# A change to a kernel

A Trainium2 kernel in raw Bass. Each change is traced through the code before it is run; then its result is given, and at the end why.

## The inputs

From the reference program:

~~~python
kernel_name = 'mk_adaln_d1_jaxref_r8_660649'
_drawn_inputs = setup_inputs
def setup_inputs(seed: int=0):
    np.random.seed(seed)
    _w = jnp.asarray
    def _L0_attn_setup():
        import jax, jax.numpy as jnp
        import numpy as np
        B, L, C = (4, 128, 128)
        H = 8
        D = C // H
        MAX_SAMPLES = 32
        HALF_S = MAX_SAMPLES // 2
        S = 2 * HALF_S + 1
        K = 64
        MAX_FREQ = 16.0
        MIN_FREQ = 1.0
        def _silu(v):
            return v * jax.nn.sigmoid(v)
        key = jax.random.key(seed)
        ks = jax.random.split(key, 6)
        x = jax.random.normal(ks[0], (B, L, C), dtype=jnp.float32)
        wave_w = jax.random.normal(ks[1], (2 * H, C), dtype=jnp.float32) * 0.02
        wave_b = jnp.zeros((2 * H,), dtype=jnp.float32)
        kernel_w = jax.random.normal(ks[2], (H * K, C), dtype=jnp.float32) * (0.1 / np.sqrt(C))
        kernel_b = jnp.zeros((H * K,), dtype=jnp.float32)
        out_w = jax.random.normal(ks[3], (C, C), dtype=jnp.float32) * (0.1 / np.sqrt(C))
        return {'x': x, 'wave_w': wave_w, 'wave_b': wave_b, 'kernel_w': kernel_w, 'kernel_b': kernel_b, 'out_w': out_w}
    _L0_attn_in = _L0_attn_setup()
    def _L0_ffn_setup():
        import jax, jax.numpy as jnp
        import numpy as np
        TOP_K = 2
        key = jax.random.key(seed)
        ks = jax.random.split(key, 5)
        B, S, H, E = (2, 128, 128, 8)
        return {'hidden_states': jax.random.normal(ks[0], (B, S, H), dtype=jnp.float32), 'router_w': jax.random.normal(ks[1], (E, H), dtype=jnp.float32) * 0.02, 'router_b': jax.random.normal(ks[2], (E,), dtype=jnp.float32) * 0.02, 'expert_w': jax.random.normal(ks[3], (E, H, H), dtype=jnp.float32) * 0.02, 'expert_b': jax.random.normal(ks[4], (E, H), dtype=jnp.float32) * 0.02}
    _L0_ffn_in = _L0_ffn_setup()
    _L0_c = _w((lambda *s: np.random.randn(*s).astype(np.float32) * 0.05)(16, 128))
    _L0_wmod = _w((lambda *s: np.random.randn(*s).astype(np.float32) * 0.05)(128, 6 * 128) * 128 ** (-0.5))
    _d = {'L0_attn_x': _L0_attn_in['x'], 'L0_attn_wave_w': _L0_attn_in['wave_w'], 'L0_attn_wave_b': _L0_attn_in['wave_b'], 'L0_attn_kernel_w': _L0_attn_in['kernel_w'], 'L0_attn_kernel_b': _L0_attn_in['kernel_b'], 'L0_attn_out_w': _L0_attn_in['out_w'], 'L0_ffn_router_w': _L0_ffn_in['router_w'], 'L0_ffn_router_b': _L0_ffn_in['router_b'], 'L0_ffn_expert_w': _L0_ffn_in['expert_w'], 'L0_ffn_expert_b': _L0_ffn_in['expert_b'], 'L0_c': _L0_c, 'L0_wmod': _L0_wmod}
    _x0 = _d['L0_attn_x']
    _d['L0_attn_x'] = jax.random.normal(jax.random.fold_in(jax.random.key(seed), 1), (16, 256, 128), dtype=_x0.dtype)
    del _x0
    return _d
def setup_inputs(seed=0):
    import zlib
    import numpy as np
    out = dict(_drawn_inputs(seed))
    spreads = {'L0_attn_wave_b': (0.0, 0.8), 'L0_attn_kernel_b': (0.0, 0.8)}
    factors = {'L0_attn_wave_w': 8.0,
     'L0_attn_kernel_w': 8.0,
     'L0_attn_out_w': 8.0,
     'L0_ffn_router_b': 2.758,
     'L0_ffn_expert_b': 8.0}
    for name, (base, spread) in spreads.items():
        noise = np.random.default_rng([zlib.crc32(name.encode()), seed]).standard_normal(out[name].shape)
        drawn = base * np.exp(spread * noise) if base else spread * noise
        out[name] = jnp.asarray(drawn.astype(out[name].dtype))
    for name, factor in factors.items():
        out[name] = (out[name] * factor).astype(out[name].dtype)
    return out
~~~

## The kernel

This version passes the check below. Parts that the changes do not touch are left out, as marked.

~~~python
from contextlib import ExitStack
import numpy as np
import concourse.bass as bass
from concourse import mybir
ALU = mybir.AluOpType
ACT = mybir.ActivationFunctionType
AX = mybir.AxisListType
F32 = mybir.dt.float32
BF16 = mybir.dt.bfloat16
I16 = mybir.dt.int16
P = 128
B, L, C = 16, 256, 128
LT = L // P
H, D = 8, 16
S, HALF = 33, 16
E = 8
EM = E - 1
EPS = 1e-5
NP = 3
NW = H * S
HG = 3
NG = -(-H // HG)
UNITS = ((0, 1),) + tuple((i, 2) for i in range(1, B - 1, 2)) + ((B - 1, 1),)
NU = len(UNITS)
BT = 2 * LT
BLK = 6
NB = -(-L // BLK)
SHIFT = 28
STAGES = ((5, 0, 9), (4, 12, 45), (3, 4, 50), (2, 0, 46), (1, 0, 44), (0, 0, 43))
NGRID = 50
WIDE = 64
ROWS = H + 1
RW = ROWS * S
MW = NB * BLK
OVER = MW - L
AW = MW + OVER
END, FAR = 19, 10
FREQ_MID, FREQ_T = 8.5, 7.5
PHASE = 16.0
ROUND = 12582912.0
def constants():
# ... lines 42 to 51 left out
    c["ends"] = np.broadcast_to(np.tile(ends, BT).reshape(1, -1), (P, BT * 2 * END)).astype(np.float32)
    p = np.arange(P, dtype=np.float32)
    c["lcol"] = np.stack([P + p if bt % LT else L - 1 - p for bt in range(BT)], axis=1)
    c["erow"] = np.broadcast_to(np.tile(np.arange(E, dtype=np.float32), NP), (P, NP * E)).copy()
# ... lines 56 to 59 left out
PACKS = {
# ... lines 61 to 68 left out
def build(nc, t):
    ctx = ExitStack()
    with ctx:
        def sb(name, shape, dt=F32):
            return ctx.enter_context(nc.sbuf_tensor(name, shape, dt))
        def bank(name):
            return ctx.enter_context(nc.psum_tensor(name, [P, 512], F32))
        def sem(name):
            return ctx.enter_context(nc.semaphore(name))
# ... lines 78 to 108 left out
        mu1 = sb("mu1", [P, BT]); nm1 = sb("nm1", [P, BT])
        xn1 = sb("xn1", [P, BT, C])
        hT = sb("hT", [P, BT * P])
        hs = [sb(f"hs{i}", [P, BT, H, 2 * D]) for i in range(2)]
        T = [sb(f"T{i}", [P, BT, ROWS, WIDE]) for i in range(2)]
# ... lines 114 to 122 left out
        AT = sb("AT", [P, BT, H, AW])
        A = [sb(f"A{i}", [P, LT, H, L]) for i in range(2)]
# ... lines 125 to 128 left out
        mu2 = sb("mu2", [P, BT]); nm2 = sb("nm2", [P, BT])
        xn2 = sb("xn2", [P, BT, C])
# ... lines 131 to 138 left out
        scratch = nc.dram_tensor("mask_rows", (2, EM, BT * P), BF16, kind="Internal").ap()
# ... lines 140 to 154 left out
        a_sum1 = sem("a_sum1"); a_mu1 = sem("a_mu1"); a_sq1 = sem("a_sq1"); g_ve1 = sem("g_ve1"); g_rs1 = sem("g_rs1"); a_xn1 = sem("a_xn1")
        v_bs2 = sem("v_bs2"); v_mv2 = sem("v_mv2"); v_ve2 = sem("v_ve2")
        a_mu2 = sem("a_mu2"); a_sq2 = sem("a_sq2"); g_ve2 = sem("g_ve2"); g_rs2 = sem("g_rs2"); a_xn2 = sem("a_xn2")
        v_we = sem("v_we"); g_nm1 = sem("g_nm1"); g_nm2 = sem("g_nm2")
        t_xT = sem("t_xT"); a_hT = sem("a_hT"); t_hb = sem("t_hb"); a_hs = sem("a_hs")
        t_row = sem("t_row"); a_row = sem("a_row"); a_th = sem("a_th")
        v_sum = sem("v_sum"); v_f = sem("v_f"); v_fp = sem("v_fp"); v_inv = sem("v_inv"); v_lin = sem("v_lin"); a_u = sem("a_u"); a_uR = sem("a_uR")
# ... lines 162 to 167 left out
        t_x2T = sem("t_x2T"); a_h2T = sem("a_h2T"); t_lg = sem("t_lg"); v_lg = sem("v_lg")
        v_top = sem("v_top"); v_topi = sem("v_topi"); v_hit = sem("v_hit");
        t_mk = sem("t_mk"); a_mk = sem("a_mk"); t_mb = sem("t_mb"); v_hm = sem("v_hm")
        t_gb = sem("t_gb"); a_gb = sem("a_gb"); v_own = sem("v_own"); t_px = sem("t_px"); v_acc = sem("v_acc"); v_fin = sem("v_fin"); g_sum = sem("g_sum"); g_out = sem("g_out")
        t_moe = sem("t_moe"); a_moe = sem("a_moe"); t_out = sem("t_out"); v_out = sem("v_out")
        block = ctx.enter_context(nc.Block())
        N_ZERO = 5
        LAST = NU - 1
        LATE = NU - 2
        EARLY = 2
        def spread(ap, shape, axis):
            return ap.unsqueeze(axis).to_broadcast(shape)
        def run(i, lag, stage, *args):
            if 0 <= i + lag < NU:
                stage(i + lag, *args)
        def second(i, lag, stage, *args):
            if 0 <= i + lag < NU and UNITS[i + lag][1] == 2:
                stage(i + lag, *args)
        def before(n):
            return UNITS[n][0] if n < NU else B
        def tiles(n):
            return LT * UNITS[n][1]
        def of_x(n):
            return x[:, LT * before(n):LT * before(n) + tiles(n), :]
        def rows_of(name, n):
            i0, ni = UNITS[n]
            return t[name][i0:i0 + ni].rearrange("b (t p) c -> p (b t) c", p=P)
        def h2T_of(n):
            return h2L if n == LAST else h2T
        def mkT_of(n):
            return mkL if n == LAST else mkT
        def four_banks(k):
            return (pT[0], pT[1], pR[0], pR[1])[k % 4]
        LATE_TILES = [(n, bt) for n in (LATE, LAST) for bt in range(tiles(n))]
        NQ = len(LATE_TILES)
        def late_x(q):
            n, bt = LATE_TILES[q]
            return of_x(n)[:, bt, :]
        def late_gate(q):
            n, bt = LATE_TILES[q]
            return gbr[:, before(n) - before(LATE) + bt // LT, :]
        def scale_of(k, n, b):
            return modT[:, k, before(n) + b:before(n) + b + 1]
        def start_of(n, bt, rows):
            if bt % LT == 0:
                return T[n % 2][:, bt, rows, SHIFT + S - 1:SHIFT - 1:-1]
            return T[n % 2][:, bt, rows, SHIFT:SHIFT + S]
        def cells_of(bt):
            return AT[:, bt, :, MW - 1::-1] if bt % LT == 0 else AT[:, bt, :, OVER:AW]
        @block.sync
        def _(sp):
            def load_x(n):
                sp.dma_start(of_x(n), rows_of("x", n)).then_inc(d_x[n], 16)
            load_x(0)
            sp.dma_start(packs["first"][:, :], t["first"]).then_inc(d_first, 16)
            sp.dma_start(proj[:, 0:NW + H], t["proj"][:, 0:NW + H]).then_inc(d_proj, 16)
            sp.dma_start(proj[:, NW + H:NW + 2 * H], t["proj"][:, NW + 32:NW + 40]).then_inc(d_proj, 16)
            load_x(1)
            sp.dma_start(packs["early"][:, :], t["early"]).then_inc(d_early, 16)
            sp.dma_start(bits[:, :, :], t["bits"].rearrange("p (k j) -> p k j", j=NGRID)).then_inc(d_bits, 16)
            sp.dma_start(packs["experts"][:, :], t["experts"]).then_inc(d_exp, 16)
            sp.wait_ge(a_hT, 1)
            load_x(2)
            sp.dma_start(packs["late"][:, :], t["late"]).then_inc(d_late, 16)
            sp.dma_start(rb[:, :], t["rb"].rearrange("(a e) -> a e", a=1).to_broadcast([P, E])).then_inc(d_late, 16)
            for n in range(3, NU):
                load_x(n)
            def masks(n):
                if n >= LATE:
                    return
                w = tiles(n) * P
                sp.wait_ge(a_mk, n + 1)
                if n >= 2:
                    sp.wait_ge(d_mkb[n % 2], 16 * (n // 2))
                sp.dma_start(scratch[n % 2][:, 0:w], mkT[0:EM, 0:w]).then_inc(d_mk, 16)
                sp.wait_ge(d_mk, 16 * (n + 1))
                if n >= 2:
                    sp.wait_ge(v_hm, before(n - 1))
                sp.dma_start(mkb[n % 2][:, :, 0:w], spread(scratch[n % 2][:, 0:w], [P, EM, w], 0)).then_inc(d_mkb[n % 2], 16)
            def store(n):
                if n < LATE:
                    sp.wait_ge(v_out, n + 1)
                else:
                    sp.wait_ge(g_out, NQ - 1 if n == LAST else tiles(LATE))
                    if n == LAST:
                        sp.wait_ge(v_fin, 3)
                sp.dma_start(rows_of("out", n), of_x(n)).then_inc(d_out, 16)
            for i in range(-2, NU + 2):
                run(i, -1, masks)
                run(i, -2, store)
            sp.wait_ge(d_out, 16 * NU)
        @block.gpsimd
        def _(pool):
            nc.gpsimd.memset(mhalf[:, :], -0.5).then_inc(g_zero, 1)
            nc.gpsimd.memset(proj[:, NW + 2 * H:RW], 0.0).then_inc(g_zero, 1)
            nc.gpsimd.memset(kbl[:, NW + 2 * H:RW], 0.0).then_inc(g_zero, 1)
            for i in range(2):
                nc.gpsimd.memset(hs[i][:, :, :, :], 0.0).then_inc(g_zero, 1)
            pool.wait_ge(g_zero, 1)
            def variance(w, sq, ve, done, count):
                nc.gpsimd.tensor_scalar(ve[:, 0:w], sq[:, 0:w], 1.0 / C, EPS, ALU.mult, ALU.add).then_inc(done, 1)
                pool.wait_ge(done, count)
            def rstd(n, ve, rs, out, mu, nm, last):
                w = tiles(n)
                nc.gpsimd.tensor_tensor(rs[:, 0:w], ve[:, 0:w], mhalf[:, 0:w], ALU.pow).then_inc(out, 1)
                pool.wait_ge(out, n + 1)
                nc.gpsimd.tensor_tensor(nm[:, 0:w], mu[:, 0:w], rs[:, 0:w], ALU.mult).then_inc(last, 1)
            def rstd1(n):
                if n > 0:
                    pool.wait_ge(a_xn1, n)
                if n < EARLY:
                    pool.wait_ge(v_ve1, n + 1)
                else:
                    pool.wait_ge(a_sq1, n - EARLY + 1)
                    variance(tiles(n), sq1, ve1, g_ve1, n - EARLY + 1)
                rstd(n, ve1, rs1, g_rs1, mu1, nm1, g_nm1)
            def rstd2(n):
                if n > 0:
                    pool.wait_ge(a_xn2, n)
                if n < LATE:
                    pool.wait_ge(a_sq2, n + 1)
                    variance(tiles(n), sq2, ve2, g_ve2, n + 1)
                else:
                    pool.wait_ge(v_ve2, n - LATE + 1)
                rstd(n, ve2, rs2, g_rs2, mu2, nm2, g_nm2)
            for i in range(-2, NU + 2):
                run(i, -1, rstd2)
                run(i, 2, rstd1)
            for q in range(NQ - 1):
                pool.wait_ge(v_acc, E * (q + 1))
                if q == 0:
                    pool.wait_ge(a_gb, 1)
                nc.gpsimd.tensor_tensor(acc[:, q, 0, :], acc[:, q, 0, :], acc[:, q, 1, :], ALU.add).then_inc(g_sum, 1)
                pool.wait_ge(g_sum, 2 * q + 1)
                nc.gpsimd.tensor_tensor(acc[:, q, 0, :], acc[:, q, 0, :], late_gate(q), ALU.mult).then_inc(g_sum, 1)
                pool.wait_ge(g_sum, 2 * q + 2)
                nc.gpsimd.tensor_tensor(late_x(q), acc[:, q, 0, :], late_x(q), ALU.add).then_inc(g_out, 1)
        @block.scalar
        def _(act):
# ... lines 307 to 312 left out
            act.dma_start(wmod[:, 2 * C:6 * C], t["wmod"][:, 2 * C:6 * C]).then_inc(d_wmod[1], 16)
            def squares(n, junk, total, mu, meant, count, sq, done):
                w = tiles(n)
                nc.scalar.activation(mu[:, 0:w], total[:, 0:w], ACT.Copy, scale=-1.0 / C).then_inc(meant, 1)
                act.wait_ge(meant, count)
                for bt in range(w):
                    ins = nc.scalar.activation(junk[:, bt, :], of_x(n)[:, bt, :], ACT.Square, bias=mu[:, bt:bt + 1],
                                               accum_out=sq[:, bt:bt + 1])
                ins.then_inc(done, 1)
            def sums1(n):
                if n < EARLY:
                    return
                act.wait_ge(d_x[n], 16)
                act.wait_ge(t_xT, n)
                act.wait_ge(g_nm1, n)
                for bt in range(tiles(n)):
                    ins = nc.scalar.activation(xn1[:, bt, :], of_x(n)[:, bt, :], ACT.Copy, accum_out=sum1[:, bt:bt + 1])
                ins.then_inc(a_sum1, 1)
            def squares1(n):
                if n < EARLY:
                    return
                act.wait_ge(a_sum1, n - EARLY + 1)
                squares(n, xn1, sum1, mu1, a_mu1, n - EARLY + 1, sq1, a_sq1)
            def stats2(n):
                act.wait_ge(v_x2, n + 1)
                if n > 0:
                    act.wait_ge(t_x2T, n)
                    act.wait_ge(g_nm2, n)
                squares(n, xn2, sum2, mu2, a_mu2, n + 1, sq2, a_sq2)
            def clear(bt):
                nc.scalar.activation(T[1][:, bt, :, :], spread(warm[:, 0:WIDE], [P, ROWS, WIDE], 1), ACT.Copy).then_inc(a_zero, 1)
            def normal(n, ready, xn, rs, nm, done):
                act.wait_ge(ready, n + 1)
                for bt in range(tiles(n)):
                    ins = nc.scalar.activation(xn[:, bt, :], of_x(n)[:, bt, :], ACT.Identity,
                                               bias=nm[:, bt:bt + 1], scale=rs[:, bt:bt + 1])
                ins.then_inc(done, 1)
            def norm1(n):
                act.wait_ge(d_x[n], 16)
                if n > 0:
                    act.wait_ge(t_xT, n)
                normal(n, g_nm1, xn1, rs1, nm1, a_xn1)
            def norm2(n):
                if n >= LATE:
                    act.wait_ge(t_x2T, n)
                normal(n, g_nm2, xn2, rs2, nm2, a_xn2)
            def front_hT(n):
                if n == 0:
                    act.wait_ge(v_modT, 2)
                act.wait_ge(t_xT, n + 1)
                if n > 0:
                    act.wait_ge(t_row, LT * before(n))
                    act.wait_ge(t_hb, n)
                for b in range(UNITS[n][1]):
                    nc.scalar.activation(hT[:, b * L:(b + 1) * L], pX[:, b * L:(b + 1) * L], ACT.Identity,
                                         bias=scale_of(0, n, b), scale=scale_of(1, n, b)).then_inc(a_hT, 1)
            def front_row(n, *own):
                for bt in (q for q in own if q < tiles(n)):
                    g = LT * before(n) + bt
# ... lines 372 to 421 left out
            def front_fall(n):
                w = tiles(n)
                act.wait_ge(a_abs, BLK * (n + 1))
                nc.scalar.activation(c[:, 0:w, :], c[:, 0:w, :], ACT.Relu, bias=1.0, scale=-1.0).then_inc(a_c, 1)
            def mid_A(n, b, halves=(0, 1)):
                img = before(n) + b
                if n > 0:
                    act.wait_ge(t_ao, before(n - 1) + min(b, UNITS[n - 1][1] - 1) + 1)
                for m in halves:
                    for j in range(H // 2):
                        k = 4 * m + j
                        act.wait_ge(t_A, 8 * img + k + 1)
                        nc.scalar.activation(A[b][:, m, 2 * j:2 * j + 2, :].rearrange("p h l -> p (h l)"), four_banks(k)[:, :],
                                             ACT.Copy).then_inc(a_A, 1)
# ... lines 436 to 441 left out
            def mid_y(n):
                w = tiles(n) * P
                act.wait_ge(t_y, n + 1)
                if n > 0:
                    act.wait_ge(t_g, n)
                nc.scalar.activation(y[:, 0:w], pY[:, 0:w], ACT.Silu).then_inc(a_y, 1)
            def mid_gate(n):
                if n == 0:
                    act.wait_ge(v_gate, 3)
                act.wait_ge(a_y, n + 1)
                for b in range(UNITS[n][1]):
                    nc.scalar.activation(y[:, b * L:(b + 1) * L], y[:, b * L:(b + 1) * L], ACT.Copy,
                                         scale=scale_of(2, n, b)).then_inc(a_g, 1)
            def back_h2T(n):
                act.wait_ge(t_x2T, n + 1)
                if n == 0:
                    act.wait_ge(v_modT, 4)
                if n > 0 and n != LAST:
                    act.wait_ge(v_hm, before(n))
                    act.wait_ge(t_lg, n)
                for b in range(UNITS[n][1]):
                    nc.scalar.activation(h2T_of(n)[:, b * L:(b + 1) * L], pX[:, b * L:(b + 1) * L], ACT.Identity,
                                         bias=scale_of(3, n, b), scale=scale_of(4, n, b)).then_inc(a_h2T, 1)
            def back_mk(n):
                w = tiles(n) * P
                act.wait_ge(t_mk, n + 1)
                if 0 < n < LAST:
                    act.wait_ge(t_moe, before(n))
                    act.wait_ge(d_mk, 16 * n)
                nc.scalar.activation(mkT_of(n)[:, 0:w], pL[0:NP * E, 0:w], ACT.Copy).then_inc(a_mk, 1)
            def back_moe(n):
                if n > 0:
                    act.wait_ge(t_out, n)
                act.wait_ge(t_moe, before(n + 1))
                for b in range(UNITS[n][1]):
                    nc.scalar.activation(moeT[:, b * L:(b + 1) * L], pE[:, b * L:(b + 1) * L], ACT.Copy,
                                         scale=scale_of(5, n, b)).then_inc(a_moe, 1)
            def gate_rows():
                act.wait_ge(t_gb, 1)
                nc.scalar.activation(gbr[:, :, :].rearrange("p b c -> p (b c)"), pX[:, 0:3 * C], ACT.Copy).then_inc(a_gb, 1)
            for i in range(-2, LAST):
# ... lines 483 to 500 left out
                if i == -1:
                    clear(3)
                    act.wait_ge(d_first, 16)
                    nc.scalar.activation(ident16[:, :], ident, ACT.Copy).then_inc(a_id, 1)
                run(i, -1, stats2)
                if i >= 0:
# ... lines 507 to 524 left out
            front_fall(LAST)
            mid_y(LATE)
            mid_gate(LATE)
            gate_rows()
            mid_A(LAST, 0)
            norm2(LATE)
            mid_ao(LAST)
            back_h2T(LATE)
            mid_y(LAST)
            mid_gate(LAST)
            back_mk(LATE)
            back_moe(LATE - 1)
            norm2(LAST)
            back_h2T(LAST)
            back_mk(LAST)
        @block.vector
        def _(dve):
            def parts_of(x_, rest, parts, done):
                nc.vector.tensor_copy(parts[:, 0, :], x_).then_inc(done, 1)
                dve.wait_ge(done, 1)
                nc.vector.tensor_tensor(rest, x_, parts[:, 0, :], ALU.subtract).then_inc(done, 1)
                dve.wait_ge(done, 2)
                nc.vector.tensor_copy(parts[:, 1, :], rest).then_inc(done, 1)
                dve.wait_ge(done, 3)
                nc.vector.tensor_tensor(parts[:, 2, :], rest, parts[:, 1, :], ALU.subtract).then_inc(done, 1)
            def on_partitions(parts, sums_, out, of_part, done):
                dve.wait_ge(done, 4)
                nc.vector.tensor_scalar(sums_[:, 0, :], parts[:, 0, :], of_part[:, 0:1], None, ALU.mult).then_inc(done, 1)
                dve.wait_ge(done, 5)
                nc.vector.scalar_tensor_tensor(sums_[:, 1, :], parts[:, 1, :], of_part[:, 1:2], sums_[:, 0, :],
                                               ALU.mult, ALU.add).then_inc(done, 1)
                dve.wait_ge(done, 6)
                nc.vector.scalar_tensor_tensor(out, parts[:, 2, :], of_part[:, 2:3], sums_[:, 1, :],
                                               ALU.mult, ALU.add).then_inc(done, 1)
            def start():
                nc.vector.memset(warm[:, :], 0.0).then_inc(v_zero, 1)
                nc.vector.memset(one[:, :], 1.0).then_inc(v_zero, 1)
                nc.vector.memset(T[0][:, :, :, :], 0.0).then_inc(v_zero, 1)
            def projection_parts():
                dve.wait_ge(d_kb, 32)
                dve.wait_ge(g_zero, 3)
                parts_of(kbl[:, :], kbr[:, :], kbs, v_kbp)
            def projection_rows():
                dve.wait_ge(d_first, 16)
                on_partitions(kbs, kbt, kbp[:, :], ident[0:NP, 0:NP], v_kbp)
            def expert_parts():
                dve.wait_ge(d_exp, 16)
                parts_of(eb, ebr[:, :], ebs, v_ebp)
                on_partitions(ebs, ebt, ebp[:, :], pmask, v_ebp)
# ... lines 574 to 579 left out
            def modulation(part):
# ... lines 581 to 584 left out
                dve.wait_ge(v_modT, 2 * part + 1)
                nc.vector.tensor_scalar(modT[:, 3 * part + 1, :], modT[:, 3 * part + 1, :], 1.0, None, ALU.add).then_inc(v_modT, 1)
            def gates():
                gate = modT[:, 2:6:3, :]
                dve.wait_ge(v_modT, 3)
                nc.vector.tensor_scalar(gsT[:, :, :], gate, 0.0, 2.0, ALU.is_ge, ALU.mult)
                nc.vector.scalar_tensor_tensor(gaT[:, :, :], gate, -1.0, gate, ALU.mult, ALU.max).then_inc(v_gate, 1)
                dve.wait_ge(v_gate, 1)
                nc.vector.tensor_scalar(gaT[:, :, :], gaT[:, :, :], 0.25, None, ALU.max).then_inc(v_gate, 1)
                dve.wait_ge(v_gate, 2)
                nc.vector.scalar_tensor_tensor(gate, gsT[:, :, :], -1.0, gaT[:, :, :], ALU.add, ALU.mult).then_inc(v_gate, 1)
            def stats1(n):
                w = tiles(n)
# ... lines 598 to 604 left out
                ins.then_inc(v_mv1, 1)
                dve.wait_ge(v_mv1, n + 1)
                if n > 0:
                    dve.wait_ge(g_nm1, n)
                nc.vector.tensor_scalar(mu1[:, 0:w], mv1[:, 0:w, 0], -1.0, None, ALU.mult)
                nc.vector.tensor_scalar(ve1[:, 0:w], mv1[:, 0:w, 1], EPS, None, ALU.add).then_inc(v_ve1, 1)
            def stats2(n):
                w = tiles(n)
                dve.wait_ge(v_x2, n + 1)
                for bt in range(w):
                    ins = nc.vector.bn_stats(st2[:, bt, :], of_x(n)[:, bt, :])
                ins.then_inc(v_bs2, 1)
                dve.wait_ge(v_bs2, n - LATE + 1)
                for bt in range(w):
                    ins = nc.vector.bn_aggr(mv2[:, bt, :], st2[:, bt, :])
                ins.then_inc(v_mv2, 1)
                dve.wait_ge(v_mv2, n - LATE + 1)
                dve.wait_ge(g_nm2, n)
                nc.vector.tensor_scalar(mu2[:, 0:w], mv2[:, 0:w, 0], -1.0, None, ALU.mult)
                nc.vector.tensor_scalar(ve2[:, 0:w], mv2[:, 0:w, 1], EPS, None, ALU.add).then_inc(v_ve2, 1)
            def line(n):
                w = tiles(n)
                dve.wait_ge(a_th, n + 1)
                if n == 0:
                    dve.wait_ge(d_early, 16)
                nc.vector.tensor_reduce(sums[:, 0:w, :], th[:, 0:w, :, :], AX.X, ALU.add).then_inc(v_sum, 1)
                dve.wait_ge(v_sum, n + 1)
                nc.vector.tensor_scalar(f[:, 0:w], sums[:, 0:w, 0], FREQ_T / H, FREQ_MID, ALU.mult, ALU.add).then_inc(v_f, 1)
                nc.vector.scalar_tensor_tensor(lp[:, 0:w], sums[:, 0:w, 1], PHASE / H, lcol[:, 0:w], ALU.mult,
                                               ALU.add).then_inc(v_fp, 1)
                dve.wait_ge(v_f, n + 1)
                nc.vector.reciprocal(invf[:, 0:w], f[:, 0:w]).then_inc(v_inv, 1)
                dve.wait_ge(v_fp, n + 1)
                nc.vector.tensor_scalar(lpe[:, 0:w, 0], lp[:, 0:w], -1.0, 1.0, ALU.mult, ALU.add)
                nc.vector.tensor_scalar(lpe[:, 0:w, 1], lp[:, 0:w], 2.0 - L, None, ALU.add).then_inc(v_lpe, 1)
                dve.wait_ge(v_inv, n + 1)
                nc.vector.scalar_tensor_tensor(nlf[:, 0:w], lp[:, 0:w], -1.0, invf[:, 0:w], ALU.mult, ALU.mult).then_inc(v_lin, 1)
                nc.vector.tensor_tensor(fe[:, 0:w, :], spread(f[:, 0:w], [P, w, 2 * END], 2), ends[:, 0:w, :],
                                        ALU.mult).then_inc(v_fe, 1)
            def both(n):
                return fe[:, 0:tiles(n), :].rearrange("p a (e s) -> p a e s", e=2)
# ... lines 646 to 651 left out
            def ends_of(n):
                dve.wait_ge(v_pe, n + 1)
                nc.vector.tensor_scalar(kap[:, 0:tiles(n), :, :], both(n), 0.0, 1.0, ALU.max, ALU.min).then_inc(v_kap, 1)
            def places(n):
                w = tiles(n)
                dve.wait_ge(a_uR, n + 1)
                nc.vector.scalar_tensor_tensor(eI[:, 0:w, :], uR[:, 0:w, :], ROUND, jcol[:, 0:w, :], ALU.subtract,
                                               ALU.add).then_inc(v_eI, 1)
            def moves(n):
                nc.vector.tensor_scalar(sc[:, 0:tiles(n), :], uR[:, 0:tiles(n), 0:NB], ROUND, -float(HALF), ALU.subtract,
                                        ALU.max).then_inc(v_sc, 1)
# ... lines 663 to 670 left out
            def offset(n):
                w = tiles(n)
                dve.wait_ge(v_sc, n + 1)
                nc.vector.scalar_tensor_tensor(sf[:, 0:w, :], sc[:, 0:w, :], float(HALF), u[:, 0:w, 0:NB],
                                               ALU.min, ALU.subtract).then_inc(v_sf, 1)
# ... lines 676 to 724 left out
            def set_ends(n, b):
                dve.wait_ge(v_mult, LT * (before(n) + b + 1))
                dve.wait_ge(v_endw, 2 * (n + 1))
                nc.vector.tensor_copy(AT[:, 2 * b:2 * b + 2, :, OVER:AW:L - 1],
                                      endw[:, 2 * b:2 * b + 2, :, :].rearrange("p t e h -> p t h e")).then_inc(v_end, 1)
            def residual(n):
                dve.wait_ge(t_g, n + 1)
                if n > 0:
                    dve.wait_ge(a_mu2, min(n, LATE))
                for bt in range(tiles(n)):
                    ins = nc.vector.scalar_tensor_tensor(of_x(n)[:, bt, :], pY[:, bt * C:(bt + 1) * C], 1.0, of_x(n)[:, bt, :],
                                                         ALU.mult, ALU.add, accum_out=sum2[:, bt:bt + 1])
                ins.then_inc(v_x2, 1)
            def route(n):
                logits(n)
                best(n)
                hits(n)
# ... lines 742 to 762 left out
            def masked(n, b):
# ... lines 764 to 768 left out
                nc.vector.tensor_tensor(hm[b][:, :, :], mkb[n % 2][:, :, b * L:(b + 1) * L],
                                        spread(h2T[:, b * L:(b + 1) * L], [P, EM, L], 1),
                                        ALU.mult).then_inc(v_hm, 1)
            def total(n):
                dve.wait_ge(t_out, n + 1)
                nc.vector.tensor_tensor(of_x(n), pE[:, 0:tiles(n) * C].rearrange("p (a c) -> p a c", c=C),
                                        of_x(n),
                                        ALU.add).then_inc(v_out, 1)
            def owners(n):
                w = tiles(n)
                dve.wait_ge(v_hit, n + 1)
                nc.vector.tensor_tensor(own_of(n), hit[:, 0:w, 0, 0:E], hit[:, 0:w, 1, 0:E], ALU.add).then_inc(v_own, 1)
            def own_of(n):
                return own[:, 0:tiles(n), :] if n == LATE else ownL[:, :, :]
            def late_sum(q):
                n, bt = LATE_TILES[q]
                dve.wait_ge(v_own, n - LATE + 1)
                for k in range(E):
                    if k % 4 == 0:
                        dve.wait_ge(t_px, 2 * q + k // 4 + 1)
                    src = four_banks(2 * q + k // 4)[:, (k % 4) * C:(k % 4 + 1) * C]
                    half = acc[:, q, k % 2, :]
                    if k < 2:
                        ins = nc.vector.tensor_scalar(half, src, own_of(n)[:, bt, k:k + 1], None, ALU.mult)
                    else:
                        dve.wait_ge(v_acc, E * q + k - 1)
                        ins = nc.vector.scalar_tensor_tensor(half, src, 1.0 if k == EM else own_of(n)[:, bt, k:k + 1], half,
                                                             ALU.mult, ALU.add)
                    ins.then_inc(v_acc, 1)
            def late_total(q):
                dve.wait_ge(v_acc, E * (q + 1))
                dve.wait_ge(a_gb, 1)
                nc.vector.tensor_tensor(acc[:, q, 0, :], acc[:, q, 0, :], acc[:, q, 1, :], ALU.add).then_inc(v_fin, 1)
                dve.wait_ge(v_fin, 1)
                nc.vector.tensor_tensor(acc[:, q, 0, :], acc[:, q, 0, :], late_gate(q), ALU.mult).then_inc(v_fin, 1)
                dve.wait_ge(v_fin, 2)
                nc.vector.tensor_tensor(late_x(q), acc[:, q, 0, :], late_x(q), ALU.add).then_inc(v_fin, 1)
            start()
            stats1(0)
# ... lines 808 to 859 left out
            stats2(LATE)
            dve.wait_ge(g_rs2, LATE + 1)
            masked(LATE - 1, 1)
            route(LATE)
            owners(LATE)
            residual(LAST)
            stats2(LAST)
            late_sum(0)
            total(LATE - 1)
            late_sum(1)
            late_sum(2)
            route(LAST)
            owners(LAST)
# ... lines 873 to 876 left out
        def _(pe):
            mm = nc.tensor.matmul
            def warm_up(count, bank=pE):
                for _ in range(count):
                    mm(bank[:, :], warm[:, 0:P], warm[:, :], start=True, stop=True)
# ... lines 882 to 884 left out
            def modulation(part, ks):
                pe.wait_ge(d_wmod[part], 16)
                for k in ks:
                    ins = mm(pL[:, k * B:(k + 1) * B], wmod[:, k * C:(k + 1) * C], scT[:, :], start=True, stop=True)
                ins.then_inc(t_mod, 1)
# ... lines 890 to 919 left out
            def front_hb(n):
                pe.wait_ge(a_hT, before(n + 1))
                for bt in range(tiles(n)):
                    ins = nc.tensor.transpose(pX[:, bt * P:(bt + 1) * P], hT[:, bt * P:(bt + 1) * P], ident)
                ins.then_inc(t_hb, 1)
            def mid_A(n, b, m):
                img = before(n) + b
                if m == 0:
                    pe.wait_ge(v_end, img + 1)
                for j in range(H // 2):
                    k = 4 * m + j
                    if 8 * img + k >= 4:
                        pe.wait_ge(a_A, 8 * img + k - 3)
                    if j == 2:
                        pe.wait_ge(a_row, LT * before(min(n + 2, NU)))
                    for a in range(2):
                        for i in range(LT):
                            c0 = (2 * a + i) * P
                            ins = nc.tensor.transpose(four_banks(k)[:, c0:c0 + P],
                                                      AT[:, 2 * b + i, 2 * j + a, OVER + m * P:OVER + (m + 1) * P], ident)
                    ins.then_inc(t_A, 1)
# ... lines 941 to 954 left out
            def mid_y(n):
                w = tiles(n) * P
                if n == 0:
                    pe.wait_ge(d_late, 32)
                pe.wait_ge(a_ao, n + 1)
                mm(pY[:, 0:w], owT, aoT[:, 0:w], start=True, stop=True).then_inc(t_y, 1)
            def mid_gate(n):
                pe.wait_ge(a_g, before(n + 1))
                for bt in range(tiles(n)):
                    ins = nc.tensor.transpose(pY[:, bt * C:(bt + 1) * C], y[:, bt * P:(bt + 1) * P], ident)
                ins.then_inc(t_g, 1)
            def back_x2T(n):
                pe.wait_ge(a_xn2, n + 1)
                if n == LATE:
                    pe.wait_ge(a_gb, 1)
                pe.wait_ge(a_hs, min(n + 3, NU))
                if n > 0:
                    pe.wait_ge(a_h2T, before(n))
                for bt in range(tiles(n)):
                    ins = nc.tensor.transpose(pX[:, bt * P:(bt + 1) * P], xn2[:, bt, :], ident)
                ins.then_inc(t_x2T, 1)
            def back_logits(n):
                if n == 0:
                    pe.wait_ge(d_late, 32)
                    pe.wait_ge(v_modT, 3)
                pe.wait_ge(a_h2T, before(n + 1))
                if n > 0:
                    pe.wait_ge(a_mk, n)
                for bt in range(tiles(n)):
                    ins = mm(pL[:, bt * E:(bt + 1) * E], h2T_of(n)[:, bt * P:(bt + 1) * P], rwT, start=True, stop=True)
                ins.then_inc(t_lg, 1)
            def back_mk(n):
                pe.wait_ge(v_hit, n + 1)
                if n == 0:
                    pe.wait_ge(a_id, 1)
                for bt in range(tiles(n)):
                    for k in range(2):
                        ins = mm(pL[0:NP * E, bt * P:(bt + 1) * P], hit[:, bt, k, :], ident16[:, :],
                                 start=(k == 0), stop=(k == 1))
                ins.then_inc(t_mk, 1)
            def gate_rows():
                pe.wait_ge(a_h2T, before(LATE))
                for b in range(3):
                    ins = nc.tensor.transpose(pX[:, b * C:(b + 1) * C],
                                              modT[:, 5, before(LATE) + b:before(LATE) + b + 1].to_broadcast([P, P]), ident)
                ins.then_inc(t_gb, 1)
            def late_rows(q, half):
                n, bt = LATE_TILES[q]
                if q >= 2:
                    pe.wait_ge(v_acc, E * (q - 2) + 4 * half + 4)
                dst = four_banks(2 * q + half)
                rows = slice(bt * P, (bt + 1) * P)
                ins = mm(dst[:, :], h2T_of(n)[:, rows], weT[:, 4 * half:4 * half + 4, :].rearrange("p e c -> p (e c)"),
                         start=True, stop=(half == 0))
                if half == 1:
                    pe.wait_ge(a_mk, n + 1)
                    ins = mm(dst[:, 3 * C:4 * C], mkT_of(n)[:, rows], ebp[:, :], start=False, stop=True)
                ins.then_inc(t_px, 1)
            def back_experts(n, b, own=range(EM)):
                img = before(n) + b
                if own[0] == 0:
# ... lines 1016 to 1023 left out
            def back_plain(n):
                if n == 0:
                    pe.wait_ge(v_ebp, 7)
                    pe.wait_ge(v_we, 2)
                if n > 0:
                    pe.wait_ge(v_out, n)
# ... lines 1030 to 1033 left out
            def back_out(n):
                pe.wait_ge(a_moe, before(n + 1))
                for bt in range(tiles(n)):
                    ins = nc.tensor.transpose(pE[:, bt * P:(bt + 1) * P], moeT[:, bt * P:(bt + 1) * P], ident)
                ins.then_inc(t_out, 1)
            for i in range(-2, LAST):
                second(i, -1, mid_A, 1, 0)
                run(i, 1, front_xT)
                second(i, -1, mid_A, 1, 1)
                second(i, -1, mid_attend, 1, 0)
                second(i, -1, mid_attend, 1, 1)
                run(i, 1, front_row, 0)
                run(i, -1, mid_y)
                run(i, 1, front_row, 1)
                run(i, -1, mid_gate)
                run(i, 1, front_row, 2, 3)
                if i == -1:
                    modulation(1, range(2, 6))
# ... lines 1052 to 1098 left out
            back_mk(LATE)
            late_rows(0, 0)
            late_rows(0, 1)
            back_out(LATE - 1)
            late_rows(1, 0)
            late_rows(1, 1)
            back_x2T(LAST)
            late_rows(2, 0)
            late_rows(2, 1)
            back_logits(LAST)
            late_rows(3, 0)
            back_mk(LAST)
            late_rows(3, 1)
            for q in range(4, NQ):
                late_rows(q, 0)
                late_rows(q, 1)
def kernel(L0_attn_x, L0_attn_wave_w, L0_attn_wave_b, L0_attn_kernel_w, L0_attn_kernel_b, L0_attn_out_w,
           L0_ffn_router_w, L0_ffn_router_b, L0_ffn_expert_w, L0_ffn_expert_b, L0_c, L0_wmod):
    import concourse.bacc as bacc
    from concourse.bass_utils import run_bass_kernel_spmd
    a = lambda x: np.ascontiguousarray(np.asarray(x))
    K = L0_attn_kernel_w.shape[0] // H
    arrays = constants()
    arrays["x"] = a(L0_attn_x)
    arrays["kwl"] = a(np.asarray(L0_attn_kernel_w).reshape(H, K, C)[:, :S].transpose(2, 0, 1)).reshape(C, NW)
    kb = np.zeros(NG * HG * S, np.float32)
    kb[:NW] = np.asarray(L0_attn_kernel_b).reshape(H, K)[:, :S].reshape(NW)
    arrays["kb"] = kb.reshape(NG, HG * S).T
    arrays["kbl"] = a(np.asarray(L0_attn_kernel_b).reshape(H, K)[:, :S].reshape(1, NW))
    arrays["wvT"], arrays["wvb"] = np.zeros((C, 40), np.float32), np.zeros((40, 1), np.float32)
    for r0, r1 in ((0, 0), (32, H)):
        arrays["wvT"][:, r0:r0 + H] = np.asarray(L0_attn_wave_w)[r1:r1 + H].T
        arrays["wvb"][r0:r0 + H, 0] = np.asarray(L0_attn_wave_b)[r1:r1 + H]
    arrays["owT"] = a(np.asarray(L0_attn_out_w).T)
    arrays["rwT"] = a(np.asarray(L0_ffn_router_w).T)
    arrays["rb"] = a(L0_ffn_router_b)
    arrays["weT"] = a(np.asarray(L0_ffn_expert_w).transpose(2, 0, 1))
    arrays["eb"] = a(np.tile(np.asarray(L0_ffn_expert_b), (NP, 1)))
    arrays["cT"] = a(np.asarray(L0_c).T)
    arrays["wmod"] = a(L0_wmod)
    for pack, (rows, columns) in PACKS.items():
        arrays[pack] = np.concatenate([np.reshape(arrays.pop(n), (rows, width)) for n, width in columns], axis=1)
    nc = bacc.Bacc("TRN2", target_bir_lowering=False, num_devices=1)
    t, feed = {}, {}
    for name, v in arrays.items():
        v = a(v)
        feed[f"in_{name}"] = v
        t[name] = nc.dram_tensor(f"in_{name}", v.shape, mybir.dt.from_np(v.dtype), kind="ExternalInput").ap()
    t["mod"] = nc.dram_tensor("mod_rows", (B, 6, C), F32, kind="Internal").ap()
    t["weights"] = nc.dram_tensor("weights", (NW, L), F32, kind="Internal").ap()
    t["out"] = nc.dram_tensor("out_0", (B, L, C), F32, kind="ExternalOutput").ap()
    build(nc, t)
    r = run_bass_kernel_spmd(nc, [feed], core_ids=[0])
    return r.results[0]["out_0"]
~~~

## The check

Each version is built for the chip and then run in the instruction-level simulator with its race detector on. The run must end, and the outputs must be finite and agree with the reference within bounds. A version can fail by a data race, a semaphore race, a deadlock, NaN or inf, wrong values, a read of memory that it has not written, or a refusal by the build. The simulator fills memory that was never written with NaN and refuses most reads of bytes that still belong to an earlier tile. The race detector takes semaphore waits and drains, with what follows from them, as order. Queue order serves between TensorE's matmuls and transposes, except in the row-tile case below; on another engine it does not order a compute instruction's write after an earlier compute instruction's read, whatever the distance. It also counts as data races, when nothing orders them, two engines on one PSUM bank and 32-partition quadrant, reads included; two matmuls from different row tiles of one tiling mode into one bank and quadrant; and two Pool instructions in which different Q7 cores both read or both write the same 16 partitions, the cores being counted from each operand's start partition. A wait on an engine's compute instruction covers its earlier compute instructions. Most reads of SBUF or PSUM bytes last written under another tensor's name are refused, padding included.

## Change 1, to the kernel above

~~~diff
--- before.py
+++ after.py
@@ -155,7 +155,7 @@
         a_sum1 = sem("a_sum1"); a_mu1 = sem("a_mu1"); a_sq1 = sem("a_sq1"); g_ve1 = sem("g_ve1"); g_rs1 = sem("g_rs1"); a_xn1 = sem("a_xn1")
         v_bs2 = sem("v_bs2"); v_mv2 = sem("v_mv2"); v_ve2 = sem("v_ve2")
         a_mu2 = sem("a_mu2"); a_sq2 = sem("a_sq2"); g_ve2 = sem("g_ve2"); g_rs2 = sem("g_rs2"); a_xn2 = sem("a_xn2")
-        v_we = sem("v_we"); g_nm1 = sem("g_nm1"); g_nm2 = sem("g_nm2")
+        v_we = sem("v_we"); a_nm1 = sem("a_nm1"); a_nm2 = sem("a_nm2")
         t_xT = sem("t_xT"); a_hT = sem("a_hT"); t_hb = sem("t_hb"); a_hs = sem("a_hs")
         t_row = sem("t_row"); a_row = sem("a_row"); a_th = sem("a_th")
         v_sum = sem("v_sum"); v_f = sem("v_f"); v_fp = sem("v_fp"); v_inv = sem("v_inv"); v_lin = sem("v_lin"); a_u = sem("a_u"); a_uR = sem("a_uR")
@@ -168,7 +168,7 @@
         t_x2T = sem("t_x2T"); a_h2T = sem("a_h2T"); t_lg = sem("t_lg"); v_lg = sem("v_lg")
         v_top = sem("v_top"); v_topi = sem("v_topi"); v_hit = sem("v_hit");
         t_mk = sem("t_mk"); a_mk = sem("a_mk"); t_mb = sem("t_mb"); v_hm = sem("v_hm")
-        t_gb = sem("t_gb"); a_gb = sem("a_gb"); v_own = sem("v_own"); t_px = sem("t_px"); v_acc = sem("v_acc"); v_fin = sem("v_fin"); g_sum = sem("g_sum"); g_out = sem("g_out")
+        t_gb = sem("t_gb"); a_gb = sem("a_gb"); v_own = sem("v_own"); t_px = sem("t_px"); a_acc = sem("a_acc"); v_acc = sem("v_acc"); v_fin = sem("v_fin"); g_sum = sem("g_sum"); g_out = sem("g_out")
         t_moe = sem("t_moe"); a_moe = sem("a_moe"); t_out = sem("t_out"); v_out = sem("v_out")
         block = ctx.enter_context(nc.Block())
         N_ZERO = 5
@@ -200,6 +200,9 @@
             return (pT[0], pT[1], pR[0], pR[1])[k % 4]
         LATE_TILES = [(n, bt) for n in (LATE, LAST) for bt in range(tiles(n))]
         NQ = len(LATE_TILES)
+        ED = E - 2
+        def own_of(n):
+            return own[:, 0:tiles(n), :] if n == LATE else ownL[:, :, :]
         def late_x(q):
             n, bt = LATE_TILES[q]
             return of_x(n)[:, bt, :]
@@ -267,11 +270,9 @@
             def variance(w, sq, ve, done, count):
                 nc.gpsimd.tensor_scalar(ve[:, 0:w], sq[:, 0:w], 1.0 / C, EPS, ALU.mult, ALU.add).then_inc(done, 1)
                 pool.wait_ge(done, count)
-            def rstd(n, ve, rs, out, mu, nm, last):
+            def rstd(n, ve, rs, out):
                 w = tiles(n)
                 nc.gpsimd.tensor_tensor(rs[:, 0:w], ve[:, 0:w], mhalf[:, 0:w], ALU.pow).then_inc(out, 1)
-                pool.wait_ge(out, n + 1)
-                nc.gpsimd.tensor_tensor(nm[:, 0:w], mu[:, 0:w], rs[:, 0:w], ALU.mult).then_inc(last, 1)
             def rstd1(n):
                 if n > 0:
                     pool.wait_ge(a_xn1, n)
@@ -280,7 +281,7 @@
                 else:
                     pool.wait_ge(a_sq1, n - EARLY + 1)
                     variance(tiles(n), sq1, ve1, g_ve1, n - EARLY + 1)
-                rstd(n, ve1, rs1, g_rs1, mu1, nm1, g_nm1)
+                rstd(n, ve1, rs1, g_rs1)
             def rstd2(n):
                 if n > 0:
                     pool.wait_ge(a_xn2, n)
@@ -289,12 +290,12 @@
                     variance(tiles(n), sq2, ve2, g_ve2, n + 1)
                 else:
                     pool.wait_ge(v_ve2, n - LATE + 1)
-                rstd(n, ve2, rs2, g_rs2, mu2, nm2, g_nm2)
+                rstd(n, ve2, rs2, g_rs2)
             for i in range(-2, NU + 2):
                 run(i, -1, rstd2)
                 run(i, 2, rstd1)
             for q in range(NQ - 1):
-                pool.wait_ge(v_acc, E * (q + 1))
+                pool.wait_ge(v_acc, ED * (q + 1))
                 if q == 0:
                     pool.wait_ge(a_gb, 1)
                 nc.gpsimd.tensor_tensor(acc[:, q, 0, :], acc[:, q, 0, :], acc[:, q, 1, :], ALU.add).then_inc(g_sum, 1)
@@ -324,7 +325,7 @@
                     return
                 act.wait_ge(d_x[n], 16)
                 act.wait_ge(t_xT, n)
-                act.wait_ge(g_nm1, n)
+                act.wait_ge(a_nm1, n)
                 for bt in range(tiles(n)):
                     ins = nc.scalar.activation(xn1[:, bt, :], of_x(n)[:, bt, :], ACT.Copy, accum_out=sum1[:, bt:bt + 1])
                 ins.then_inc(a_sum1, 1)
@@ -337,12 +338,16 @@
                 act.wait_ge(v_x2, n + 1)
                 if n > 0:
                     act.wait_ge(t_x2T, n)
-                    act.wait_ge(g_nm2, n)
+                    act.wait_ge(a_nm2, n)
                 squares(n, xn2, sum2, mu2, a_mu2, n + 1, sq2, a_sq2)
             def clear(bt):
                 nc.scalar.activation(T[1][:, bt, :, :], spread(warm[:, 0:WIDE], [P, ROWS, WIDE], 1), ACT.Copy).then_inc(a_zero, 1)
-            def normal(n, ready, xn, rs, nm, done):
+            def normal(n, ready, xn, rs, mu, nm, minus, done):
                 act.wait_ge(ready, n + 1)
+                for bt in range(tiles(n)):
+                    ins = nc.scalar.activation(nm[:, bt:bt + 1], mu[:, bt:bt + 1], ACT.Copy, scale=rs[:, bt:bt + 1])
+                ins.then_inc(minus, 1)
+                act.wait_ge(minus, n + 1)
                 for bt in range(tiles(n)):
                     ins = nc.scalar.activation(xn[:, bt, :], of_x(n)[:, bt, :], ACT.Identity,
                                                bias=nm[:, bt:bt + 1], scale=rs[:, bt:bt + 1])
@@ -351,11 +356,11 @@
                 act.wait_ge(d_x[n], 16)
                 if n > 0:
                     act.wait_ge(t_xT, n)
-                normal(n, g_nm1, xn1, rs1, nm1, a_xn1)
+                normal(n, g_rs1, xn1, rs1, mu1, nm1, a_nm1, a_xn1)
             def norm2(n):
                 if n >= LATE:
                     act.wait_ge(t_x2T, n)
-                normal(n, g_nm2, xn2, rs2, nm2, a_xn2)
+                normal(n, g_rs2, xn2, rs2, mu2, nm2, a_nm2, a_xn2)
             def front_hT(n):
                 if n == 0:
                     act.wait_ge(v_modT, 2)
@@ -525,6 +530,13 @@
             front_fall(LAST)
             mid_y(LATE)
             mid_gate(LATE)
+            def late_first(q):
+                n, bt = LATE_TILES[q]
+                act.wait_ge(v_own, n - LATE + 1)
+                act.wait_ge(t_px, 2 * q + 1)
+                for k in range(2):
+                    nc.scalar.activation(acc[:, q, k, :], four_banks(2 * q)[:, k * C:(k + 1) * C], ACT.Copy,
+                                         scale=own_of(n)[:, bt, k:k + 1]).then_inc(a_acc, 1)
             gate_rows()
             mid_A(LAST, 0)
             norm2(LATE)
@@ -533,10 +545,16 @@
             mid_y(LAST)
             mid_gate(LAST)
             back_mk(LATE)
+            late_first(0)
             back_moe(LATE - 1)
             norm2(LAST)
+            late_first(1)
             back_h2T(LAST)
+            late_first(2)
+            late_first(3)
             back_mk(LAST)
+            late_first(4)
+            late_first(5)
         @block.vector
         def _(dve):
             def parts_of(x_, rest, parts, done):
@@ -605,7 +623,7 @@
                 ins.then_inc(v_mv1, 1)
                 dve.wait_ge(v_mv1, n + 1)
                 if n > 0:
-                    dve.wait_ge(g_nm1, n)
+                    dve.wait_ge(a_nm1, n)
                 nc.vector.tensor_scalar(mu1[:, 0:w], mv1[:, 0:w, 0], -1.0, None, ALU.mult)
                 nc.vector.tensor_scalar(ve1[:, 0:w], mv1[:, 0:w, 1], EPS, None, ALU.add).then_inc(v_ve1, 1)
             def stats2(n):
@@ -619,7 +637,7 @@
                     ins = nc.vector.bn_aggr(mv2[:, bt, :], st2[:, bt, :])
                 ins.then_inc(v_mv2, 1)
                 dve.wait_ge(v_mv2, n - LATE + 1)
-                dve.wait_ge(g_nm2, n)
+                dve.wait_ge(a_nm2, n)
                 nc.vector.tensor_scalar(mu2[:, 0:w], mv2[:, 0:w, 0], -1.0, None, ALU.mult)
                 nc.vector.tensor_scalar(ve2[:, 0:w], mv2[:, 0:w, 1], EPS, None, ALU.add).then_inc(v_ve2, 1)
             def line(n):
@@ -778,25 +796,22 @@
                 w = tiles(n)
                 dve.wait_ge(v_hit, n + 1)
                 nc.vector.tensor_tensor(own_of(n), hit[:, 0:w, 0, 0:E], hit[:, 0:w, 1, 0:E], ALU.add).then_inc(v_own, 1)
-            def own_of(n):
-                return own[:, 0:tiles(n), :] if n == LATE else ownL[:, :, :]
             def late_sum(q):
                 n, bt = LATE_TILES[q]
                 dve.wait_ge(v_own, n - LATE + 1)
-                for k in range(E):
-                    if k % 4 == 0:
+                for k in range(2, E):
+                    if k in (2, 4):
                         dve.wait_ge(t_px, 2 * q + k // 4 + 1)
-                    src = four_banks(2 * q + k // 4)[:, (k % 4) * C:(k % 4 + 1) * C]
                     half = acc[:, q, k % 2, :]
-                    if k < 2:
-                        ins = nc.vector.tensor_scalar(half, src, own_of(n)[:, bt, k:k + 1], None, ALU.mult)
+                    if k < 4:
+                        dve.wait_ge(a_acc, 2 * q + k - 1)
                     else:
-                        dve.wait_ge(v_acc, E * q + k - 1)
-                        ins = nc.vector.scalar_tensor_tensor(half, src, 1.0 if k == EM else own_of(n)[:, bt, k:k + 1], half,
-                                                             ALU.mult, ALU.add)
-                    ins.then_inc(v_acc, 1)
+                        dve.wait_ge(v_acc, ED * q + k - 3)
+                    nc.vector.scalar_tensor_tensor(half, four_banks(2 * q + k // 4)[:, (k % 4) * C:(k % 4 + 1) * C],
+                                                   1.0 if k == EM else own_of(n)[:, bt, k:k + 1], half,
+                                                   ALU.mult, ALU.add).then_inc(v_acc, 1)
             def late_total(q):
-                dve.wait_ge(v_acc, E * (q + 1))
+                dve.wait_ge(v_acc, ED * (q + 1))
                 dve.wait_ge(a_gb, 1)
                 nc.vector.tensor_tensor(acc[:, q, 0, :], acc[:, q, 0, :], acc[:, q, 1, :], ALU.add).then_inc(v_fin, 1)
                 dve.wait_ge(v_fin, 1)
@@ -865,8 +880,8 @@
             residual(LAST)
             stats2(LAST)
             late_sum(0)
+            late_sum(1)
             total(LATE - 1)
-            late_sum(1)
             late_sum(2)
             route(LAST)
             owners(LAST)
@@ -1001,7 +1016,9 @@
             def late_rows(q, half):
                 n, bt = LATE_TILES[q]
                 if q >= 2:
-                    pe.wait_ge(v_acc, E * (q - 2) + 4 * half + 4)
+                    if half == 0:
+                        pe.wait_ge(a_acc, 2 * (q - 2) + 2)
+                    pe.wait_ge(v_acc, ED * (q - 2) + 4 * half + 2)
                 dst = four_banks(2 * q + half)
                 rows = slice(bt * P, (bt + 1) * P)
                 ins = mm(dst[:, :], h2T_of(n)[:, rows], weT[:, 4 * half:4 * half + 4, :].rearrange("p e c -> p (e c)"),
@@ -1039,12 +1056,18 @@
             for i in range(-2, LAST):
                 second(i, -1, mid_A, 1, 0)
                 run(i, 1, front_xT)
+                if i == 1:
+                    warm_up(2)
                 second(i, -1, mid_A, 1, 1)
                 second(i, -1, mid_attend, 1, 0)
                 second(i, -1, mid_attend, 1, 1)
                 run(i, 1, front_row, 0)
+                if i == 1:
+                    warm_up(2)
                 run(i, -1, mid_y)
                 run(i, 1, front_row, 1)
+                if i == 1:
+                    warm_up(1)
                 run(i, -1, mid_gate)
                 run(i, 1, front_row, 2, 3)
                 if i == -1:
@@ -1099,19 +1122,20 @@
             back_mk(LATE)
             late_rows(0, 0)
             late_rows(0, 1)
+            late_rows(1, 0)
             back_out(LATE - 1)
-            late_rows(1, 0)
+            back_x2T(LAST)
             late_rows(1, 1)
-            back_x2T(LAST)
             late_rows(2, 0)
             late_rows(2, 1)
             back_logits(LAST)
             late_rows(3, 0)
+            late_rows(3, 1)
+            late_rows(4, 0)
             back_mk(LAST)
-            late_rows(3, 1)
-            for q in range(4, NQ):
-                late_rows(q, 0)
-                late_rows(q, 1)
+            late_rows(4, 1)
+            late_rows(5, 0)
+            late_rows(5, 1)
 def kernel(L0_attn_x, L0_attn_wave_w, L0_attn_wave_b, L0_attn_kernel_w, L0_attn_kernel_b, L0_attn_out_w,
            L0_ffn_router_w, L0_ffn_router_b, L0_ffn_expert_w, L0_ffn_expert_b, L0_c, L0_wmod):
     import concourse.bacc as bacc
~~~

### Trace

1. Hunks in order.
- Semaphores: `g_nm1`/`g_nm2` become `a_nm1`/`a_nm2`; `a_acc` is new.
- `ED = E - 2` = 6; `own_of` moves to build scope.
- Pool `rstd` loses `pool.wait_ge(out, n + 1)` and the `nm` product. The late loop now waits for `ED * (q + 1)` on `v_acc`.
- Scalar `sums1`, `stats2`, `normal`: `nm` is now computed on the scalar engine from `mu` and `rs`, counted by `a_nm1`/`a_nm2`.
- New scalar `late_first(q)`: reads bank `four_banks(2 * q)`, columns 0..255, writes `acc[:, q, 0..1, :]`, increments `a_acc` twice. It is called for q = 0..5.
- Vector `stats1`/`stats2` wait on `a_nm1`/`a_nm2`. `late_sum` starts at k = 2, and `late_sum(1)` moves before `total(LATE - 1)`.
- PE: new waits in `late_rows`, five warm-up matmuls into `pE` at i = 1, and a new tail order.

2. Constants. `UNITS` has 1 + 7 + 1 = 9 entries, so LAST = 8, LATE = 7. Unit 7 is images 13 and 14 (4 tiles) and unit 8 is image 15 (2 tiles). NQ = 6, with q 0..3 in unit 7 and q 4..5 in unit 8.

3. Is `nm` legal and ordered? `nc.scalar.activation(nm[:, bt:bt + 1], mu[:, bt:bt + 1], ACT.Copy, scale=rs[:, bt:bt + 1])` is an SBUF operation with a [P, 1] scale, a form the Trainium skill's ScalarE page gives. The wait `act.wait_ge(minus, n + 1)` stands before the bias read, with one increment per unit on the last column. For n = 0 and 1, `mu1` comes from the vector engine, the instruction before the `v_ve1` increment; Pool waits on that and the scalar engine waits on `g_rs1`. For later n the scalar engine writes `mu1` and waits on `a_mu1`. Reads follow writes.

4. Does a rewrite of `nm`, `mu`, `rs` or `ve` overtake an old read? `nm` at unit n: `g_rs1 >= n + 1` comes from a Pool instruction after `pool.wait_ge(a_xn1, n)`, so unit n - 1's bias reads are done. `mu1` by scalar: `act.wait_ge(a_nm1, n)` stands in `sums1`. `mu1` by vector at n = 1: `dve.wait_ge(a_nm1, 1)`. The removed Pool wait also guarded `ve`: unit n + 1's `variance` runs after `a_xn1 >= n + 1`, whose producer waited for `g_rs1 >= n + 1`, so the pow has finished. `sq1` rewritten in `squares1(n)` follows `a_nm1 >= n`, hence `g_rs1 >= n`, hence the variance. The second norm has the same chain through `a_xn2`, `g_rs2` and `a_nm2`.

5. Could the scalar engine now wait on its own later work? `sums1(n)` waits for `a_nm1 >= n`, which `norm1(n - 1)` produces. Scalar `stats2(n)` already waits for `t_x2T >= n`, and `back_x2T` waits for `a_xn2 >= n`, so `norm2(n - 1)` is already earlier in the queue. For `sums1`, `t_xT` does the same only if `front_xT` waits on `a_xn1`; that function is left out. Vector `stats2(8)` needs `norm2(7)`, which precedes `mid_gate(LAST)`, itself needed by `residual(LAST)` before it. No printed cycle.

6. Warm-up at i = 1. Same-engine writes of zeros to `pE`. Unit 0's `mid_y` and `mid_gate` are issued in this same trip around them, and unit 0's `pE` results depend on `residual(0)` after `t_g`. No live printed `pE` data is there. Lines between are left out.

7. Does the late tail deadlock? `late_first(0)` needs `t_px` 1 from `late_rows(0, 0)`, which has no wait of its own, and `v_own` 1 from `owners(LATE)`. `back_out(LATE - 1)` needs `back_moe(LATE - 1)`, next after `late_first(0)`. `late_first(1)` needs `t_px` 3, from `late_rows(1, 0)`, before `back_out`. `late_rows(2, 0)` needs `a_acc` 2 and `v_acc` 2; `late_rows(2, 1)` needs `v_acc` 6. `late_rows(3, 0)`: `a_acc` 4, `v_acc` 8. `late_rows(4, 0)`: `a_acc` 6, `v_acc` 14, from `late_sum(2)`, which precedes `route(LAST)`. `late_first(4)` needs `v_own` 2 from `owners(LAST)`; its input `back_logits(LAST)` comes in time. `late_rows(5, 1)`: `v_acc` 24, from `late_sum(3)`. It runs through on what is printed.

8. Are bank refills safe? `late_rows(2, 0)` reuses bank 0 after `a_acc >= 2` (both scalar reads) and `v_acc >= 2` (vector k = 2, 3). `late_rows(2, 1)` reuses bank 1 after `v_acc >= 6`, k = 7. Those counts fit.

9. Do the scalar and vector engines meet in one bank within a tile? Take q = 0, bank `pT[0]`. Scalar, after `t_px >= 1`: k = 0 reads columns 0..127 and raises `a_acc` to 1; k = 1 reads columns 128..255 and raises it to 2. Vector at k = 2 waits for `t_px >= 1` and `dve.wait_ge(a_acc, 2 * q + k - 1)`, which is 1. It then reads `four_banks(0)` columns 256..383, all 128 partitions of the same bank.
The scalar k = 1 read is released by nothing the vector waited on: `a_acc >= 1` only covers k = 0. The `acc` halves are disjoint (k % 2), so the wait suits SBUF data, but the bank is shared.

10. Does another wait order that pair? Before `late_sum(0)` the vector waits on scalar work only through `residual(LAST)` and `stats2(LAST)`, that is `mid_gate(LAST)` and `norm2(LATE)`, both earlier in the scalar queue than `late_first(0)`. On the scalar side, k = 1 waits on no `v_acc`. So the order is absent in both directions. For q = 1 the value is `a_acc >= 3`, covering k = 0 of q = 1 alone; for q = 5 it is 11, again one short of k = 1's 12. Only at k = 3 does the vector wait for 2q + 2.

11. Does read against read matter? The Trainium skill's PSUM page states that ScalarE and VectorE reads of one bank and quadrant collide, disjoint columns included, and that colliding reads return wrong data. The check counts this as a data race. It is also likely in time: k = 1 follows k = 0 in the scalar queue while `a_acc` = 1 releases the vector.

12. Other tail accesses. Pool's first `acc` add waits for `v_acc >= 6`, which follows k = 7 and thus both `a_acc` values. `late_total` waits for 36. Neither adds a fault.

13. Weighing. The norm rewrite, warm-ups and tail order close as far as printed. The one fault is the unordered pair of step 9, repeated for each tile: scalar k = 1 against vector k = 2 in bank `four_banks(2 * q)`. It depends on no left-out line and the sums would otherwise be right, so the forecast is that the race detector reports a PSUM bank conflict.

Verdict before the run: it fails with a data race (chance of passing: 4 in 100).

### Result

The version failed with a data race.

~~~text
PsumBankConflict: PSUM bank conflict (core 0): DVE READ(pT0) and the earlier Activation READ(pT0) both use PSUM bank 0, partitions 0-31, and nothing orders them: the earlier instruction is Activation instruction #623 and engine DVE is only synchronized with Activation instructions through #622.
Prior Instruction I-1387 : ACT Activation out=[dt.float32@acc_set+128:[[1536, 128], [1, 128]]] in=[dt.float32@pT0_set+128:[[512, 128], [1, 128]], 0, dt.float32@own_set+1:[[32, 128], [1, 1]], 0] func=ActivationFunctionType.Copy  update:S[a_acc]++1
Current Instruction I-2345 : DVE TensorScalarPtr wait:S[a_acc]>=1 out=[dt.float32@acc_set:[[1536, 128], [1, 128]]] in=[dt.float32@pT0_set+256:[[512, 128], [1, 128]], dt.float32@own_set+2:[[32, 128], [1, 1]], dt.float32@acc_set:[[1536, 128], [1, 128]]] op0=AluOpType.mult reverse0=False op1=AluOpType.add reverse1=False apply_transpose=False is_tensor_scalar_addr=False is_scalar_tensor_tensor=True is_tensor_tensor_scan=False negate_second_output=False  update:S[v_acc]++1
~~~

## Trying a fix

Step 9 found this fault. The prior Activation instruction, #623, is k = 1 of `late_first(0)` on `pT0`+128. The DVE read of `pT0`+256 is k = 2; its `a_acc>=1` covers only #622. Both scalar reads must finish first, so k = 2 needs `2 * q + 2` for every q.

~~~diff
--- before.py
+++ after.py
@@ -805,5 +805,5 @@
                     half = acc[:, q, k % 2, :]
                     if k < 4:
-                        dve.wait_ge(a_acc, 2 * q + k - 1)
+                        dve.wait_ge(a_acc, 2 * q + 2)
                     else:
                         dve.wait_ge(v_acc, ED * q + k - 3)
~~~

Both scalar reads of a tile now precede its first vector read. They wait only for `t_px` and `v_own`, never for this tile's `v_acc`, so the longer wait closes no cycle, and the last value, 12, matches twelve increments. Bank refills already wait for both engines. The failing message came from the tail, so most earlier accesses were probably checked; a hidden fault later in the tail or in left-out lines is the remaining risk. Chance of passing: 88 in 100.

The patched version passed the check.

The pass confirms that the missing order between the two reads was the fault, and the patch cures it: each tile's k = 2 now waits for both scalar reads. The patched version was not run on a chip. The only overlap given up is the colliding one, and the change's split of work stays. The same wait at k = 3 is now redundant but harmless, and the printed lines show no other place to mend.

## Why change 1 failed

Two engines that read one PSUM bank and quadrant need an order between them, even at disjoint columns. The rule is in the check's text and on the Trainium skill's PSUM page. By that page a chip raises an error and returns wrong data if the reads overlap; not run there. Before the change the vector engine alone read these banks for the late sums, so no second reader was there.

The trace in hindsight. The forecast was right. Step 9 decided it, and step 10 showed that no other wait orders the pair. The "only" in step 10 is too narrow: the printed `stats2(LATE)` also waits on scalar work before `late_sum(0)`, through `a_nm2`, and that work too is earlier in the scalar queue than `late_first(0)`. Steps 5, 6 and 7 rested partly on left-out lines (`front_xT`, the PE lines in the middle); the patched version's pass, with those lines unchanged, settles them for the check. It also bears out steps 3, 4 and 8 in the simulator.

To carry over. When part of a PSUM bank's reads moves to another engine, check that each access of the one engine to that bank and quadrant is ordered, before or after, against each access of the other. A wait for the compute instruction that produced an SBUF operand covers that instruction and the engine's earlier compute instructions, not a later one.
